# A change to a kernel

A Trainium2 kernel in raw Bass. Each change is traced through the code before it is run; then its result is given, and at the end why.

## The inputs

From the reference program:

~~~python
kernel_name = 'mk_conv_preact_d1_conv_nchw128_108dbe'
_drawn_inputs = setup_inputs
def setup_inputs(seed: int = 0):
    np.random.seed(seed)
    _w = jnp.asarray
    def _rec_inputs():
        import jax
        import jax.numpy as jnp
        _gk = jax.random.key(seed)
        x = -7.109e-05 + 0.9999 * jax.random.normal(jax.random.fold_in(_gk, 1), (8, 128, 256, 256), jnp.float32)
        return x
    x = _rec_inputs()
    def _L0_conv_setup():
        import jax, jax.numpy as jnp
        import numpy as np
        EPS = 1e-06
        key = jax.random.key(seed)
        kx, kw, kb = jax.random.split(key, 3)
        C = 128
        x = jax.random.normal(kx, (8, C, 256, 256), dtype=jnp.float32)
        W = jax.random.normal(kw, (C, C), dtype=jnp.float32) * (1.0 / np.sqrt(C))
        b = jax.random.normal(kb, (C,), dtype=jnp.float32) * 0.01
        return {'x': x, 'W': W, 'b': b}
    _L0_conv_all = _L0_conv_setup()
    _L0_conv_in = {k: v for k, v in _L0_conv_all.items() if k in ('W', 'b', )}
    del _L0_conv_all
    return {
        "x": x,
        "L0_conv_W": _L0_conv_in["W"],
        "L0_conv_b": _L0_conv_in["b"],
    }
def setup_inputs(seed=0):
    import zlib
    import numpy as np
    out = dict(_drawn_inputs(seed))
    spreads = {}
    factors = {'L0_conv_b': 8.0}
    for name, (base, spread) in spreads.items():
        noise = np.random.default_rng([zlib.crc32(name.encode()), seed]).standard_normal(out[name].shape)
        drawn = base * np.exp(spread * noise) if base else spread * noise
        out[name] = jnp.asarray(drawn.astype(out[name].dtype))
    for name, factor in factors.items():
        out[name] = (out[name] * factor).astype(out[name].dtype)
    return out
~~~

## The kernel

This version passes the check below.

~~~python
import numpy as np
import concourse.bass as bass
from concourse import mybir
from contextlib import ExitStack
F32 = mybir.dt.float32
BF16 = mybir.dt.bfloat16
ALU = mybir.AluOpType
ACT = mybir.ActivationFunctionType
AXIS_X = mybir.AxisListType.X
P = 128
GROUPS = 32
GN_EPS = 1e-5
NORM_EPS = 1e-6
TINY = 1e-30
SLOT = 1024
CHUNK = 128
TILES = 4
PARTS = SLOT // (TILES * CHUNK)
SPLIT = 4
ROWS = SPLIT * PARTS
BANK = 512
BUFFERS = 49
KEPT = 33
KEPT_FIRST = 8
KEPT_UNTIL = 42
PIVOT_STEP = 0
STATS_UNTIL = 58
STATS_DVE = 24
FIRST_DVE = 42
CHAIN_STEPS = 3
LAG_VAR = SPLIT
LAG_ROOT, LAG_FIT = LAG_VAR + 1, LAG_VAR + 2
LAG_SPREAD = LAG_VAR + CHAIN_STEPS
LAG_FACTOR = LAG_SPREAD + 1
LAG_OUT = LAG_SPREAD + 2
LAG_STORE = LAG_SPREAD + 3
NORM_LEAD = 1
LEAD = 3
STATS_LEAD = 2
STORE_STEPS = 1
DROP_STEPS = 2
LOAD_GAP = 0.62
CONST_COLS = {"group_avg": P, "sum_rows": ROWS * 32, "rows_bc": 1, "rows_c": 1, "norm_eps": 1}
def constants(channels):
    per = channels // GROUPS
    row = np.arange(P)
    piece = row % 32 // ROWS
    parts = {
        "group_avg": (row[:, None] // per == row[None] // per) / per,
        "sum_rows": np.tile(np.arange(32)[None] % ROWS == np.arange(ROWS)[:, None], (P, 1, 1)).reshape(P, -1),
        "rows_bc": ((piece == 1) | (piece == 2)).astype(np.float32)[:, None],
        "rows_c": (piece == 2).astype(np.float32)[:, None],
        "norm_eps": np.full((P, 1), NORM_EPS),
    }
    const = np.concatenate([parts[k].astype(np.float32) for k in CONST_COLS], axis=1)
    pick = np.zeros((P, ROWS, TILES), np.float32)
    for k in range(ROWS):
        for t in range(TILES):
            pick[(row // 32 == t) & (row % 32 % ROWS == k) & (piece < 3), k, t] = -0.5
    return const, pick.reshape(P, -1).astype(mybir.dt.np(BF16)), np.eye(P, dtype=np.float32)
def plan_statistics(slots, dve, until, free_phases):
    places = [t for t in range(until) if t % SPLIT in free_phases and t > PIVOT_STEP]
    begun = [(PIVOT_STEP, "dve", [PIVOT_STEP])]
    for d in range(dve - 1):
        step = places[d * len(places) // (dve - 1)]
        begun.append((step, "dve", [step]))
    passes = 2 * (slots - dve)
    at = [PIVOT_STEP + 1 + p * (until - PIVOT_STEP - 1) // passes for p in range(passes)]
    begun += [(at[p] + 0.5, "act", at[p:p + 2]) for p in range(0, passes, 2)]
    begun.sort()
    return Plan(begun)
class Places:
    def __init__(self, slots, kept, streamed, plan):
        self.slots = slots
        self.tenants = [[] for _ in range(BUFFERS)]
        drops = slots - len(kept)
        latest = {("stats", i): begin - STATS_LEAD for i, begin in enumerate(plan.begin)}
        latest.update({("stream", s): s - LEAD for s in streamed})
        begin = self.spaced(latest)
        span = {}
        for i in range(slots):
            if i < drops:
                span["stats", i] = begin["stats", i], plan.steps[i][-1] + DROP_STEPS
            else:
                span["stats", i] = begin["stats", i], slots + kept[i - drops] + LAG_STORE + STORE_STEPS
        for s in streamed:
            span["stream", s] = begin["stream", s], s + LAG_STORE + STORE_STEPS
        self.span = span
        self.buffer = {}
        for k in range(len(kept)):
            self.put(("stats", drops + k), k)
        for s in streamed:
            self.put(("stream", s), min(self.free("stream", s), key=lambda p: self.room(p, ("stream", s))[0]))
        for i in range(drops):
            self.put(("stats", i), max(self.free("stats", i), key=lambda p: min(self.room(p, ("stats", i)))))
        for p in range(BUFFERS):
            self.tenants[p].sort(key=lambda t: span[t][0] % slots)
    def spaced(self, latest):
        order = sorted(latest, key=lambda t: (latest[t], t))
        begin, after = dict(latest), latest[order[0]] + self.slots
        for _ in range(3):
            for tenant in reversed(order):
                begin[tenant] = after = min(latest[tenant], after - LOAD_GAP)
            after += self.slots
        return begin
    def put(self, tenant, p):
        self.buffer[tenant] = p
        self.tenants[p].append(tenant)
    def room(self, p, tenant):
        start, end = self.span[tenant]
        before, after = self.slots, self.slots
        for other in self.tenants[p]:
            o_start, o_end = self.span[other]
            gap = (o_start - start) % self.slots
            after = min(after, gap - (end - start))
            before = min(before, (self.slots - gap) % self.slots - (o_end - o_start))
        return before, after
    def free(self, kind, i):
        found = [p for p in range(BUFFERS) if min(self.room(p, (kind, i))) >= 0]
        assert found, (kind, i, self.span[kind, i])
        return found
    def turn(self, tenant, kind):
        same = sorted((t for t in self.tenants[self.buffer[tenant]] if t[0] == kind), key=lambda t: self.span[t][0])
        return same.index(tenant), len(same)
    def predecessors(self, tenant):
        mine = self.tenants[self.buffer[tenant]]
        at = mine.index(tenant)
        start = self.span[tenant][0]
        for k in range(1, len(mine) + 1):
            other = mine[at - k]
            o_start = self.span[other][0]
            yield other, -int((start - o_start) // self.slots) if other != tenant else 1
class Plan:
    def __init__(self, begun):
        self.engine = [engine for _, engine, _ in begun]
        self.begin = [steps[0] for _, _, steps in begun]
        self.steps = [steps for _, _, steps in begun]
        self.index = [self.engine[:i].count(e) for i, e in enumerate(self.engine)]
        self.bn_slots, self.act_slots = self.engine.count("dve"), self.engine.count("act")
    def at(self, step, engine):
        return [(i, p) for i, steps in enumerate(self.steps) if self.engine[i] == engine
                for p, t in enumerate(steps) if t == step]
def norm_gate_kernel(nc, x, w, bias, const, pick, ident, out):
    batches, _, pixels = x.shape
    slots = pixels // SLOT
    sets = slots // SPLIT
    others = KEPT - KEPT_FIRST
    kept_slots = list(range(KEPT_FIRST)) + [KEPT_FIRST + i * (KEPT_UNTIL - KEPT_FIRST) // others for i in range(others)]
    streamed_slots = [s for s in range(slots) if s not in kept_slots]
    drops = slots - KEPT
    assert slots * SLOT == pixels
    plan = plan_statistics(slots, STATS_DVE, STATS_UNTIL, range(3, SPLIT))
    first_plan = plan_statistics(slots, FIRST_DVE, STATS_UNTIL, range(SPLIT))
    assert len(plan.begin) == len(first_plan.begin) == slots
    places = Places(slots, kept_slots, streamed_slots, plan)
    def bn_before(n):
        return 0 if n == 0 else n * plan.bn_slots + (first_plan.bn_slots - plan.bn_slots)
    def act_before(n):
        if n == 0:
            return 0
        return n * (2 * plan.act_slots) + 2 * (first_plan.act_slots - plan.act_slots)
    with ExitStack() as ctx:
        def sb(name, shape, dt=F32):
            return ctx.enter_context(nc.sbuf_tensor(name, shape, dt))
        def ps(name, shape):
            return ctx.enter_context(nc.psum_tensor(name, shape, F32))
        def sem(name):
            return ctx.enter_context(nc.semaphore(name))
        tiles = sb("tiles", [P, BUFFERS, SLOT])
        squares = sb("squares", [P, 2, SLOT])
        scaled = sb("scaled", [P, 2, SLOT])
        unused = sb("unused", [P, 2, SLOT], mybir.dt.uint8)
        const_sb = sb("const_sb", [P, sum(CONST_COLS.values())])
        pick_sb = sb("pick_sb", [P, ROWS * TILES], BF16)
        w_t = sb("w_t", [P, P])
        bias_sb = sb("bias_sb", [P, 1])
        w_sum = sb("w_sum", [P, 1])
        bn = sb("bn", [P, 2 * plan.bn_slots, 6])
        act_sums = sb("act_sums", [P, 2, max(plan.act_slots, first_plan.act_slots)])
        gn = sb("gn", [P, 16])
        new_scalars = sb("new_scalars", [P, 4])
        norm_scalars = sb("norm_scalars", [P, 2])
        gate_shift = sb("gate_shift", [P, 1])
        out_shift = sb("out_shift", [P, 1])
        sum_sq = sb("sum_sq", [P, CHUNK])
        var = sb("var", [P, CHUNK])
        root = sb("root", [P, CHUNK])
        approx = sb("approx", [P, CHUNK])
        miss = sb("miss", [P, CHUNK])
        piece = sb("piece", [P, CHUNK], BF16)
        pieces = sb("pieces", [P, 2, CHUNK], BF16)
        factor = sum_sq
        sums_ps = ps("sums_ps", [P, 2, BANK // CHUNK, CHUNK])
        small_ps = sums_ps[:, 0, 0, 0:P]
        factor_ps = ps("factor_ps", [P, SLOT])
        proj_ps = ps("proj_ps", [P, 2, SLOT])
        at, col = {}, 0
        for name, n in CONST_COLS.items():
            at[name] = const_sb[:, col:col + n]
            col += n
        w_in = scaled[:, 0, 0:P]
        w_centred = scaled[:, 0, P:2 * P]
        ident_sb = scaled[:, 0, 2 * P:3 * P]
        bn_first = scaled[:, 1, 0:2 * first_plan.bn_slots * 6].rearrange("p (a b) -> p a b", b=6)
        neg_mean, inv_std, mean, gate_new = (new_scalars[:, i:i + 1] for i in range(4))
        consts_loaded = sem("consts_loaded")
        stats_loaded = [sem(f"stats_loaded{p}") for p in range(BUFFERS)]
        stream_loaded = {p: sem(f"stream_loaded{p}") for p in sorted({places.buffer["stream", s] for s in streamed_slots})}
        stored = [sem(f"stored{p}") for p in range(BUFFERS)]
        w_sum_ready = sem("w_sum_ready")
        w_centred_ready = sem("w_centred_ready")
        w_turned = sem("w_turned")
        w_ready = sem("w_ready")
        bn_done = sem("bn_done")
        act_done = sem("act_done")
        gn_step = sem("gn_step")
        group_mean_done = sem("group_mean_done")
        group_var_done = sem("group_var_done")
        gn_root_done = sem("gn_root_done")
        norm_scalars_set = sem("norm_scalars_set")
        gate_shift_set = sem("gate_shift_set")
        out_shift_set = sem("out_shift_set")
        normed = sem("normed")
        squared = sem("squared")
        summed = sem("summed")
        factors_spread = sem("factors_spread")
        scaled_done = sem("scaled_done")
        projected = sem("projected")
        gated = sem("gated")
        finished = sem("finished")
        sum_sq_done = sem("sum_sq_done")
        var_sum_done = sem("var_sum_done")
        var_done = sem("var_done")
        root_done = sem("root_done")
        root_sq_done = sem("root_sq_done")
        root_eps_done = sem("root_eps_done")
        approx_done = sem("approx_done")
        miss_done = sem("miss_done")
        miss_scaled = sem("miss_scaled")
        miss_squared = sem("miss_squared")
        factor_done = sem("factor_done")
        piece_a_done = sem("piece_a_done")
        rest_done = sem("rest_done")
        piece_b_done = sem("piece_b_done")
        pieces_done = sem("pieces_done")
        SUM_SQ_AFTER = 1
        GN_STEPS = 19
        GN_STEP = slots - 5
        def held_by(s):
            return places.buffer[("stats", drops + kept_slots.index(s)) if s in kept_slots else ("stream", s)]
        def place(s):
            return tiles[:, held_by(s), :]
        stores = [[s for s in range(slots) if held_by(s) == p] for p in range(BUFFERS)]
        def steps(own, before, nxt):
            return range(slots if own or nxt else LAG_STORE)
        def behind(step, lag, own, before, nxt=False):
            s = step - lag
            return s % slots if (before if s < 0 else own if s < slots else nxt) else None
        def set_behind(step, lag, b, own, before):
            if (step - lag) % SPLIT or behind(step, lag, own, before) is None:
                return None
            return b * sets + (step - lag) // SPLIT + 1
        def sums_of(s):
            return sums_ps[:, s // SPLIT % 2, 0:2, :]
        def wait_stats_data(eng, n, i):
            p = places.buffer["stats", i]
            turn, uses = places.turn(("stats", i), "stats")
            eng.wait_ge(stats_loaded[p], (n * uses + turn + 1) * 16)
            return tiles[:, p, :]
        def bn_of(of):
            return bn_first if of is first_plan else bn
        def pivot_of(of):
            return bn_of(of)[:, 0, 1:2]
        def over_periods(period, looks_ahead=False):
            for b in range(-1, batches + 1):
                ahead = {"more": b + 2 < batches} if looks_ahead else {}
                period(b, own=0 <= b < batches, before=b > 0, nxt=b + 1 < batches, **ahead)
        def columns(s):
            return slice(s * SLOT, (s + 1) * SLOT)
        def at_batch(array, b, s):
            return array[b, :, columns(s)]
        block = ctx.enter_context(nc.Block())
        @block.sync
        def _(sp):
            sp.dma_start(const_sb[:, :], const).then_inc(consts_loaded, 16)
            sp.dma_start(pick_sb[:, :], pick).then_inc(consts_loaded, 16)
            sp.dma_start(w_in, w).then_inc(consts_loaded, 16)
            sp.dma_start(ident_sb, ident).then_inc(consts_loaded, 16)
            sp.dma_start(bias_sb[:, :], bias).then_inc(consts_loaded, 16)
            def wait_item_done(n, i):
                of = first_plan if n == 0 else plan
                if of.engine[i] == "dve":
                    sp.wait_ge(bn_done, bn_before(n) + (of.index[i] + 1))
                else:
                    sp.wait_ge(act_done, act_before(n) + 2 * (of.index[i] + 1))
            def wait_buffer_free(tenant, b):
                for (kind, i), back in places.predecessors(tenant):
                    if 0 <= b - back + (kind == "stats") < batches:
                        break
                else:
                    return
                if kind == "stats" and i < drops:
                    wait_item_done(b - back + 1, i)
                else:
                    p = places.buffer[kind, i]
                    s = i if kind == "stream" else kept_slots[i - drops]
                    n = b - back if kind == "stream" else b - back + 1
                    sp.wait_ge(stored[p], (n * len(stores[p]) + stores[p].index(s) + 1) * 16)
            def load(tenant, b):
                kind, i = tenant
                p = places.buffer[tenant]
                wait_buffer_free(tenant, b)
                if kind == "stream":
                    sp.dma_start(tiles[:, p, :], at_batch(x, b, i)).then_inc(stream_loaded[p], 16)
                else:
                    s = streamed_slots[i] if i < drops else kept_slots[i - drops]
                    sp.dma_start(tiles[:, p, :], at_batch(x, b + 1, s)).then_inc(stats_loaded[p], 16)
            order = sorted(places.span, key=lambda t: (places.span[t][0], t))
            def period(b, own, before, nxt, more):
                for tenant in order:
                    start = places.span[tenant][0]
                    if (nxt if tenant[0] == "stats" else own) and (start >= 0 or not own):
                        load(tenant, b)
                for tenant in order:
                    start = places.span[tenant][0]
                    if start < 0 and (more if tenant[0] == "stats" else nxt):
                        load(tenant, b + 1)
            over_periods(period, looks_ahead=True)
            for p in range(BUFFERS):
                sp.wait_ge(stored[p], batches * len(stores[p]) * 16)
        @block.gpsimd
        def _(pool):
            def norm(b, step, s, own):
                batch = b if step + NORM_LEAD < slots else b + 1
                if s == 0:
                    pool.wait_ge(gn_step, (batch + 1) * GN_STEPS)
                    if own:
                        pool.wait_ge(normed, batch * slots)
                    nc.gpsimd.tensor_copy(norm_scalars[:, :], new_scalars[:, 0:2]).then_inc(norm_scalars_set, 1)
                    pool.wait_ge(norm_scalars_set, batch + 1)
                if s in streamed_slots:
                    turn, uses = places.turn(("stream", s), "stream")
                    pool.wait_ge(stream_loaded[held_by(s)], (batch * uses + turn + 1) * 16)
                nc.gpsimd.tensor_scalar(place(s), place(s), norm_scalars[:, 0:1], norm_scalars[:, 1:2],
                                        ALU.add, ALU.mult).then_inc(normed, 1)
            def finish(b, step, s, before):
                if s == 0:
                    if before:
                        pool.wait_ge(finished, b * slots)
                    nc.gpsimd.tensor_copy(out_shift[:, :], mean).then_inc(out_shift_set, 1)
                    pool.wait_ge(out_shift_set, b + 1)
                pool.wait_ge(gated, b * slots + step - LAG_OUT + 1)
                nc.gpsimd.tensor_scalar(place(s), place(s), 1.0, out_shift[:, 0:1],
                                        ALU.mult, ALU.add).then_inc(finished, 1)
            def correct(done):
                pool.wait_ge(approx_done, done)
                pool.wait_ge(miss_done, done)
                nc.gpsimd.tensor_tensor(miss[:, :], miss[:, :], approx[:, :], ALU.mult).then_inc(miss_scaled, 1)
                pool.wait_ge(miss_scaled, done)
                nc.gpsimd.tensor_tensor(miss[:, :], miss[:, :], approx[:, :], ALU.mult).then_inc(miss_squared, 1)
            def split_first(done):
                pool.wait_ge(piece_a_done, done)
                nc.gpsimd.tensor_tensor(factor[:, :], factor[:, :], piece[:, :], ALU.subtract).then_inc(rest_done, 1)
            def split_second(done, step):
                pool.wait_ge(piece_b_done, done)
                nc.gpsimd.tensor_tensor(pieces[:, (step - LAG_FIT) // SPLIT % 2, :], factor[:, :], piece[:, :],
                                        ALU.subtract).then_inc(pieces_done, 1)
            def period(b, own, before, nxt):
                for step in steps(own, before, nxt):
                    root_of = set_behind(step, LAG_ROOT, b, own, before)
                    fit_of = set_behind(step, LAG_FIT, b, own, before)
                    if (s := behind(step, -NORM_LEAD, own, before, nxt)) is not None:
                        norm(b, step, s, own)
                    if fit_of is not None:
                        split_first(fit_of)
                    if root_of is not None:
                        pool.wait_ge(root_sq_done, root_of)
                        nc.gpsimd.tensor_tensor(miss[:, :], var[:, :], miss[:, :], ALU.subtract).then_inc(miss_done, 1)
                        correct(root_of)
                    if (s := behind(step, LAG_OUT, own, before)) is not None:
                        finish(b, step, s, before)
                    if fit_of is not None:
                        split_second(fit_of, step)
            over_periods(period)
        @block.scalar
        def _(act):
            act.wait_ge(consts_loaded, 80)
            def statistics(n, step, of, count):
                for i, which in todo[:count]:
                    data = wait_stats_data(act, n, i)
                    a = of.index[i]
                    if a == 0 and which == 0:
                        act.wait_ge(bn_done, bn_before(n) + 1)
                    done = 2 * a + which
                    if n > 0 or done >= 2:
                        act.wait_ge(act_done, act_before(n) + (done - 1))
                    nc.scalar.activation(unused[:, which, :], data, (ACT.Identity, ACT.Square)[which], bias=pivot_of(of),
                                         scale=-1.0, accum_out=act_sums[:, which, a:a + 1]).then_inc(act_done, 1)
                del todo[:count]
            todo = []
            def period(b, own, before, nxt):
                of = plan if own else first_plan
                for step in steps(own, before, nxt):
                    if nxt:
                        todo.extend(of.at(step, "act"))
                    if own:
                        act.wait_ge(normed, b * slots + step + 1)
                        if before or step >= 2:
                            act.wait_ge(summed, b * slots + step - 1)
                        nc.scalar.activation(squares[:, step % 2, :], place(step), ACT.Square).then_inc(squared, 1)
                    if (done := set_behind(step, LAG_ROOT, b, own, before)) is not None:
                        act.wait_ge(var_done, done)
                        nc.scalar.activation(root[:, :], var[:, :], ACT.Sqrt).then_inc(root_done, 1)
                        act.wait_ge(root_done, done)
                        nc.scalar.add(approx[:, :], root[:, :], at["norm_eps"]).then_inc(root_eps_done, 1)
                        nc.scalar.activation(miss[:, :], root[:, :], ACT.Square).then_inc(root_sq_done, 1)
                    if (done := set_behind(step, LAG_FIT, b, own, before)) is not None:
                        act.wait_ge(factor_done, done)
                        nc.scalar.activation(piece[:, :], factor[:, :], ACT.Identity, scale=at["rows_bc"]).then_inc(piece_a_done, 1)
                        statistics(b + 1, step, of, 1)
                        act.wait_ge(rest_done, done)
                        nc.scalar.activation(piece[:, :], factor[:, :], ACT.Identity, scale=at["rows_c"]).then_inc(piece_b_done, 1)
                    if (done := set_behind(step, LAG_VAR, b, own, before)) is not None:
                        statistics(b + 1, step, of, SUM_SQ_AFTER)
                        act.wait_ge(summed, b * slots + step)
                        nc.scalar.activation(sum_sq[:, :], sums_of(step - LAG_VAR)[:, 0, :], ACT.Square).then_inc(sum_sq_done, 1)
                    statistics(b + 1, step, of, len(todo))
                    if nxt and step == GN_STEP + 3:
                        act.wait_ge(gn_step, (b + 1) * GN_STEPS + 12)
                        nc.scalar.activation(gn[:, 9:10], gn[:, 8:9], ACT.Sqrt).then_inc(gn_root_done, 1)
                    if (s := behind(step, LAG_STORE, own, before)) is not None:
                        act.wait_ge(finished, b * slots + step - LAG_STORE + 1)
                        b_of = b if step >= LAG_STORE else b - 1
                        act.dma_start(at_batch(out, b_of, s), place(s)).then_inc(stored[held_by(s)], 16)
            over_periods(period)
        @block.vector
        def _(dve):
            dve.wait_ge(consts_loaded, 80)
            nc.vector.reduce_sum(w_sum[:, :], w_in, AXIS_X).then_inc(w_sum_ready, 1)
            dve.wait_ge(w_sum_ready, 1)
            nc.vector.tensor_scalar(w_sum[:, :], w_sum[:, :], 1.0 / P, None, ALU.mult).then_inc(w_sum_ready, 1)
            dve.wait_ge(w_sum_ready, 2)
            nc.vector.tensor_scalar(w_centred, w_in, w_sum[:, 0:1], None, ALU.subtract).then_inc(w_centred_ready, 1)
            dve.wait_ge(w_turned, 1)
            nc.vector.tensor_copy(w_t[:, :], small_ps[:, 0:P]).then_inc(w_ready, 1)
            def gn_scalars(n, part, of):
                done = [(0, 9, 11, 12)[part]]
                def then(instruction):
                    done[0] += 1
                    instruction.then_inc(gn_step, 1)
                    dve.wait_ge(gn_step, n * GN_STEPS + done[0])
                def cell(i, m=1):
                    return gn[:, i:i + m]
                if part == 0:
                    total = slots * SLOT
                    bn_part = of.bn_slots / slots
                    dve.wait_ge(bn_done, bn_before(n) + of.bn_slots)
                    then(nc.vector.bn_aggr(cell(0, 2), bn_of(of)[:, 0:2 * of.bn_slots, :].rearrange("p a b -> p (a b)")))
                    dve.wait_ge(act_done, act_before(n) + 2 * of.act_slots)
                    then(nc.vector.reduce_sum(cell(2, 2), act_sums[:, :, 0:of.act_slots], AXIS_X))
                    then(nc.vector.tensor_scalar(cell(2, 2), cell(2, 2), 1.0 / total, None, ALU.mult))
                    then(nc.vector.tensor_scalar(cell(4), cell(0), pivot_of(of), None, ALU.subtract))
                    then(nc.vector.scalar_tensor_tensor(out=cell(5), in0=cell(4), scalar=cell(4), in1=cell(1),
                                                        op0=ALU.mult, op1=ALU.add))
                    then(nc.vector.scalar_tensor_tensor(out=cell(4), in0=cell(4), scalar=bn_part, in1=cell(2),
                                                        op0=ALU.mult, op1=ALU.subtract))
                    then(nc.vector.scalar_tensor_tensor(out=cell(5), in0=cell(5), scalar=bn_part, in1=cell(3),
                                                        op0=ALU.mult, op1=ALU.add))
                    then(nc.vector.scalar_tensor_tensor(out=cell(5), in0=cell(4), scalar=cell(4), in1=cell(5),
                                                        op0=ALU.mult, op1=ALU.subtract))
                    then(nc.vector.tensor_scalar(cell(6), cell(4), pivot_of(of), None, ALU.add))
                elif part == 1:
                    dve.wait_ge(group_mean_done, n + 1)
                    then(nc.vector.tensor_scalar(cell(7), cell(6), small_ps[:, 0:1], None, ALU.subtract))
                    then(nc.vector.scalar_tensor_tensor(out=cell(7), in0=cell(7), scalar=cell(7), in1=cell(5),
                                                        op0=ALU.mult, op1=ALU.subtract))
                elif part == 2:
                    dve.wait_ge(group_var_done, n + 1)
                    then(nc.vector.tensor_scalar(cell(8), small_ps[:, 1:2], 0.0, GN_EPS, ALU.max, ALU.add))
                else:
                    dve.wait_ge(gn_root_done, n + 1)
                    then(nc.vector.reciprocal(cell(10), cell(9)))
                    then(nc.vector.scalar_tensor_tensor(out=cell(11), in0=cell(8), scalar=cell(10), in1=cell(9),
                                                        op0=ALU.mult, op1=ALU.add))
                    then(nc.vector.tensor_scalar(cell(11), cell(11), 0.5, None, ALU.mult))
                    if n > 0:
                        dve.wait_ge(out_shift_set, n)
                    then(nc.vector.tensor_scalar(neg_mean, small_ps[:, 0:1], -1.0, None, ALU.mult))
                    then(nc.vector.tensor_copy(mean, small_ps[:, 0:1]))
                    then(nc.vector.tensor_scalar(gate_new, cell(11), bias_sb[:, 0:1], None, ALU.add))
                    then(nc.vector.reciprocal(inv_std, cell(11)))
                    assert done[0] == GN_STEPS
            def period(b, own, before, nxt):
                of = plan if own else first_plan
                for step in steps(own, before, nxt):
                    def scale():
                        if (s := behind(step, LAG_FACTOR, own, before)) is None:
                            return
                        count = b * slots + step - LAG_FACTOR
                        dve.wait_ge(factors_spread, count + 1)
                        if before or s >= 2:
                            dve.wait_ge(projected, count - 1)
                        nc.vector.tensor_tensor(scaled[:, s % 2, :], place(s), factor_ps[:, :], ALU.mult)\
                            .then_inc(scaled_done, 1)
                    def gate():
                        if (s := behind(step, LAG_OUT, own, before)) is None:
                            return
                        if s == 0:
                            if before:
                                dve.wait_ge(gated, b * slots)
                            nc.vector.tensor_copy(gate_shift[:, :], gate_new).then_inc(gate_shift_set, 1)
                            dve.wait_ge(gate_shift_set, b + 1)
                        dve.wait_ge(projected, b * slots + step - LAG_OUT + 1)
                        nc.vector.scalar_tensor_tensor(out=place(s), in0=proj_ps[:, s % 2, :], scalar=gate_shift[:, 0:1],
                                                       in1=place(s), op0=ALU.add, op1=ALU.mult).then_inc(gated, 1)
                    def var_of_sums(ready):
                        dve.wait_ge(sum_sq_done, ready)
                        nc.vector.scalar_tensor_tensor(out=var[:, :], in0=sum_sq[:, :], scalar=-1.0 / P,
                                                       in1=sums_of(step - LAG_VAR)[:, 1, :], op0=ALU.mult, op1=ALU.add)\
                            .then_inc(var_sum_done, 1)
                        dve.wait_ge(var_sum_done, ready)
                        nc.vector.tensor_scalar(var[:, :], var[:, :], TINY, 1.0 / (P - 1), ALU.max, ALU.mult)\
                            .then_inc(var_done, 1)
                    scale()
                    if nxt and step == GN_STEP + 3:
                        gn_scalars(b + 1, 2, of)
                    if (ready := set_behind(step, LAG_ROOT, b, own, before)) is not None:
                        dve.wait_ge(root_eps_done, ready)
                        nc.vector.reciprocal(approx[:, :], approx[:, :]).then_inc(approx_done, 1)
                    if (ready := set_behind(step, LAG_FIT, b, own, before)) is not None:
                        dve.wait_ge(miss_squared, ready)
                        nc.vector.scalar_tensor_tensor(out=factor[:, :], in0=miss[:, :], scalar=-2.0, in1=approx[:, :],
                                                       op0=ALU.add, op1=ALU.mult).then_inc(factor_done, 1)
                    gate()
                    if (ready := set_behind(step, LAG_VAR, b, own, before)) is not None:
                        var_of_sums(ready)
                    if nxt:
                        for i, _ in of.at(step, "dve"):
                            data = wait_stats_data(dve, b + 1, i)
                            j = 2 * of.index[i]
                            nc.vector.bn_stats(bn_of(of)[:, j, :], data[:, 0:BANK])
                            nc.vector.bn_stats(bn_of(of)[:, j + 1, :], data[:, BANK:SLOT]).then_inc(bn_done, 1)
                    if nxt and step == GN_STEP:
                        gn_scalars(b + 1, 0, of)
                    if nxt and step == GN_STEP + 2:
                        gn_scalars(b + 1, 1, of)
                    if nxt and step == GN_STEP + 3:
                        gn_scalars(b + 1, 3, of)
            over_periods(period)
        @block.tensor
        def _(pe):
            pe.wait_ge(consts_loaded, 80)
            pe.wait_ge(w_centred_ready, 1)
            nc.tensor.matmul(small_ps[:, 0:P], w_centred, ident_sb, start=True, stop=True).then_inc(w_turned, 1)
            pe.wait_ge(w_ready, 1)
            def chunk(h, t):
                first = (h * TILES + t) * CHUNK
                return slice(first, first + CHUNK)
            def spread(b, step, s):
                if s % SPLIT == 0:
                    pe.wait_ge(pieces_done, b * sets + (step - LAG_SPREAD) // SPLIT + 1)
                if step != LAG_SPREAD or b > 0:
                    pe.wait_ge(scaled_done, b * slots + step - LAG_SPREAD)
                for h in range(PARTS):
                    for t in range(TILES):
                        j = (s % SPLIT * PARTS + h) * TILES + t
                        mm = nc.tensor.matmul(factor_ps[:, chunk(h, t)], pick_sb[:, j:j + 1].to_broadcast([P, P]),
                                              pieces[:, s // SPLIT % 2, :], start=True, stop=True)
                mm.then_inc(factors_spread, 1)
            def sums(b, s, before):
                pe.wait_ge(squared, b * slots + s + 1)
                if s % SPLIT == 0 and (before or s >= 2 * SPLIT):
                    pe.wait_ge(var_sum_done, b * sets + s // SPLIT - 1)
                for which, data in enumerate((place(s), squares[:, s % 2, :])):
                    for h in range(PARTS):
                        k = s % SPLIT * PARTS + h
                        rows = at["sum_rows"][:, 32 * k:32 * k + 32]
                        for t in range(TILES):
                            mm = nc.tensor.matmul(sums_of(s)[32 * t:32 * t + 32, which, :], rows, data[:, chunk(h, t)],
                                                  start=(which == 0 and k == 0), stop=(which == 1 and k == ROWS - 1),
                                                  skip_group_check=True)
                mm.then_inc(summed, 1)
            def project(b, step, s):
                count = b * slots + step - LAG_FACTOR
                pe.wait_ge(scaled_done, count + 1)
                if step >= LAG_FACTOR + 2 or b > 0:
                    pe.wait_ge(gated, count - 1)
                for h in range(0, SLOT, BANK):
                    for q in range(0, P, 32):
                        mm = nc.tensor.matmul(proj_ps[q:q + 32, s % 2, h:h + BANK], w_t[:, q:q + 32],
                                              scaled[:, s % 2, h:h + BANK], start=True, stop=True)
                mm.then_inc(projected, 1)
            def period(b, own, before, nxt):
                for step in steps(own, before, nxt):
                    if nxt and step == GN_STEP + 2:
                        pe.wait_ge(gn_step, (b + 1) * GN_STEPS + 9)
                        if own:
                            pe.wait_ge(var_sum_done, b * sets + (sets - 1))
                        nc.tensor.matmul(small_ps[:, 0:1], at["group_avg"], gn[:, 6:7], start=True, stop=True)\
                            .then_inc(group_mean_done, 1)
                    if nxt and step == GN_STEP + 3:
                        pe.wait_ge(gn_step, (b + 1) * GN_STEPS + 11)
                        nc.tensor.matmul(small_ps[:, 1:2], at["group_avg"], gn[:, 7:8], start=True, stop=True)\
                            .then_inc(group_var_done, 1)
                    if (s := behind(step, LAG_SPREAD, own, before)) is not None:
                        spread(b, step, s)
                    if (s := behind(step, LAG_FACTOR, own, before)) is not None:
                        project(b, step, s)
                    if own:
                        sums(b, step, before)
            over_periods(period)
def kernel(x, L0_conv_W, L0_conv_b):
    import concourse.bacc as bacc
    from concourse.bass_utils import run_bass_kernel_spmd
    batches, channels, height, width = x.shape
    const, pick, ident = constants(channels)
    arrays = {
        "x": np.ascontiguousarray(x).reshape(batches, channels, height * width),
        "w": np.ascontiguousarray(L0_conv_W),
        "bias": np.ascontiguousarray(L0_conv_b).reshape(channels, 1),
        "const": const,
        "pick": pick,
        "ident": ident,
    }
    nc = bacc.Bacc("TRN2", target_bir_lowering=False, num_devices=1, dynamic_dma_scratch_size=1024)
    args = [nc.dram_tensor(k, a.shape, mybir.dt.from_np(a.dtype), kind="ExternalInput").ap() for k, a in arrays.items()]
    out = nc.dram_tensor("out", arrays["x"].shape, F32, kind="ExternalOutput").ap()
    norm_gate_kernel(nc, *args, out)
    result = run_bass_kernel_spmd(nc, [arrays], core_ids=[0])
    return result.results[0]["out"].reshape(x.shape)
~~~

## The check

Each version is built for the chip and then run in the instruction-level simulator with its race detector on. The run must end, and the outputs must be finite and agree with the reference within bounds. A version can fail by a data race, a semaphore race, a deadlock, NaN or inf, wrong values, a read of memory that it has not written, or a refusal by the build. The simulator fills memory that was never written with NaN and refuses most reads of bytes that still belong to an earlier tile.

## Change 1, to the kernel above

~~~diff
--- before.py
+++ after.py
@@ -262,6 +262,8 @@
             return b * sets + (step - lag) // SPLIT + 1
         def sums_of(s):
             return sums_ps[:, s // SPLIT % 2, 0:2, :]
+        def var_ps(s):
+            return sums_ps[:, s // SPLIT % 2, 2, :]
         def wait_stats_data(eng, n, i):
             p = places.buffer["stats", i]
             turn, uses = places.turn(("stats", i), "stats")
@@ -460,28 +462,22 @@
                     then(nc.vector.reduce_sum(cell(2, 2), act_sums[:, :, 0:of.act_slots], AXIS_X))
                     then(nc.vector.tensor_scalar(cell(2, 2), cell(2, 2), 1.0 / total, None, ALU.mult))
                     then(nc.vector.tensor_scalar(cell(4), cell(0), pivot_of(of), None, ALU.subtract))
-                    then(nc.vector.scalar_tensor_tensor(out=cell(5), in0=cell(4), scalar=cell(4), in1=cell(1),
-                                                        op0=ALU.mult, op1=ALU.add))
-                    then(nc.vector.scalar_tensor_tensor(out=cell(4), in0=cell(4), scalar=bn_part, in1=cell(2),
-                                                        op0=ALU.mult, op1=ALU.subtract))
-                    then(nc.vector.scalar_tensor_tensor(out=cell(5), in0=cell(5), scalar=bn_part, in1=cell(3),
-                                                        op0=ALU.mult, op1=ALU.add))
-                    then(nc.vector.scalar_tensor_tensor(out=cell(5), in0=cell(4), scalar=cell(4), in1=cell(5),
-                                                        op0=ALU.mult, op1=ALU.subtract))
+                    then(nc.vector.tensor_scalar(cell(5), cell(4), cell(4), cell(1), ALU.mult, ALU.add))
+                    then(nc.vector.tensor_scalar(cell(4), cell(4), bn_part, cell(2), ALU.mult, ALU.subtract))
+                    then(nc.vector.tensor_scalar(cell(5), cell(5), bn_part, cell(3), ALU.mult, ALU.add))
+                    then(nc.vector.tensor_scalar(cell(5), cell(4), cell(4), cell(5), ALU.mult, ALU.subtract))
                     then(nc.vector.tensor_scalar(cell(6), cell(4), pivot_of(of), None, ALU.add))
                 elif part == 1:
                     dve.wait_ge(group_mean_done, n + 1)
                     then(nc.vector.tensor_scalar(cell(7), cell(6), small_ps[:, 0:1], None, ALU.subtract))
-                    then(nc.vector.scalar_tensor_tensor(out=cell(7), in0=cell(7), scalar=cell(7), in1=cell(5),
-                                                        op0=ALU.mult, op1=ALU.subtract))
+                    then(nc.vector.tensor_scalar(cell(7), cell(7), cell(7), cell(5), ALU.mult, ALU.subtract))
                 elif part == 2:
                     dve.wait_ge(group_var_done, n + 1)
                     then(nc.vector.tensor_scalar(cell(8), small_ps[:, 1:2], 0.0, GN_EPS, ALU.max, ALU.add))
                 else:
                     dve.wait_ge(gn_root_done, n + 1)
                     then(nc.vector.reciprocal(cell(10), cell(9)))
-                    then(nc.vector.scalar_tensor_tensor(out=cell(11), in0=cell(8), scalar=cell(10), in1=cell(9),
-                                                        op0=ALU.mult, op1=ALU.add))
+                    then(nc.vector.tensor_scalar(cell(11), cell(8), cell(10), cell(9), ALU.mult, ALU.add))
                     then(nc.vector.tensor_scalar(cell(11), cell(11), 0.5, None, ALU.mult))
                     if n > 0:
                         dve.wait_ge(out_shift_set, n)
@@ -515,11 +511,11 @@
                                                        in1=place(s), op0=ALU.add, op1=ALU.mult).then_inc(gated, 1)
                     def var_of_sums(ready):
                         dve.wait_ge(sum_sq_done, ready)
-                        nc.vector.scalar_tensor_tensor(out=var[:, :], in0=sum_sq[:, :], scalar=-1.0 / P,
+                        nc.vector.scalar_tensor_tensor(out=var_ps(step - LAG_VAR), in0=sum_sq[:, :], scalar=-1.0 / P,
                                                        in1=sums_of(step - LAG_VAR)[:, 1, :], op0=ALU.mult, op1=ALU.add)\
                             .then_inc(var_sum_done, 1)
                         dve.wait_ge(var_sum_done, ready)
-                        nc.vector.tensor_scalar(var[:, :], var[:, :], TINY, 1.0 / (P - 1), ALU.max, ALU.mult)\
+                        nc.vector.tensor_scalar(var[:, :], var_ps(step - LAG_VAR), TINY, 1.0 / (P - 1), ALU.max, ALU.mult)\
                             .then_inc(var_done, 1)
                     scale()
                     if nxt and step == GN_STEP + 3:
@@ -570,7 +566,7 @@
             def sums(b, s, before):
                 pe.wait_ge(squared, b * slots + s + 1)
                 if s % SPLIT == 0 and (before or s >= 2 * SPLIT):
-                    pe.wait_ge(var_sum_done, b * sets + s // SPLIT - 1)
+                    pe.wait_ge(var_done, b * sets + s // SPLIT - 1)
                 for which, data in enumerate((place(s), squares[:, s % 2, :])):
                     for h in range(PARTS):
                         k = s % SPLIT * PARTS + h
@@ -595,7 +591,7 @@
                     if nxt and step == GN_STEP + 2:
                         pe.wait_ge(gn_step, (b + 1) * GN_STEPS + 9)
                         if own:
-                            pe.wait_ge(var_sum_done, b * sets + (sets - 1))
+                            pe.wait_ge(var_done, b * sets + (sets - 1))
                         nc.tensor.matmul(small_ps[:, 0:1], at["group_avg"], gn[:, 6:7], start=True, stop=True)\
                             .then_inc(group_mean_done, 1)
                     if nxt and step == GN_STEP + 3:
~~~

### Trace

1. The diff in order.
 - New helper `var_ps(s)` returns `sums_ps[:, s // SPLIT % 2, 2, :]`, 128 fp32 columns.
 - `gn_scalars` part 0: four `scalar_tensor_tensor` become `tensor_scalar` with a pointer as second scalar, on `gn` cells 1 to 5.
 - Part 1: one such change on cells 5 and 7. Part 3: one on cells 8 to 11.
 - `var_of_sums`: the first instruction writes `var_ps(step - LAG_VAR)` in PSUM, and the second reads it and writes `var` in SBUF.
 - PE `sums` waits on `var_done` in place of `var_sum_done`.
 - PE group mean matmul: the same exchange, value `b * sets + (sets - 1)`.

2. Place of `var_ps`. `sums_ps` is `[P, 2, BANK // CHUNK, CHUNK]` = [128, 2, 4, 128], which is 4096 bytes per partition, two banks. Index 2 covers columns 256 to 383 of a bank. `sums_of` takes `0:2`, columns 0 to 255, and `small_ps` takes columns 0 to 127 of bank 0. No bytes are shared, and no allocation grows: `factor_ps` takes 2 banks and `proj_ps` 4, so the total stays at 8.

3. Legality of the first instruction. Input `in0=sum_sq` is SBUF, `in1=sums_of(...)[:, 1, :]` is PSUM, and the output is PSUM fp32. The Trainium skill's PSUM page allows VectorE at most one tensor input from PSUM and requires 4-byte dtypes for writes. There is one PSUM input and the write is fp32. The second instruction has one PSUM input and immediate scalars. Both are admissible.

4. Who writes `var_ps` before its read? The first instruction writes all 128 partitions by 128 columns. Then `.then_inc(var_sum_done, 1)`, and `dve.wait_ge(var_sum_done, ready)` stands before the reader. For b=0, step 4: `ready` = 0 + 0 + 1 = 1, bank 0. Step 8: `ready` 2, bank 1. Step 60: `ready` 15, set 14, bank 0. Set 15 comes at step 0 of the next period: `behind` gives s = -4, admitted by `before`; `ready` = 16 + (-4)//4 + 1 = 16 for b=1. Bank: `step - LAG_VAR` = -4, -4 // 4 = -1, -1 % 2 = 1, and set 15 wrote bank 15 % 2 = 1. The negative index picks the right bank.

5. Can PE write a bank while the second DVE instruction still reads it? The reader now touches PSUM, so `var_sum_done` would no longer cover it. PE has `pe.wait_ge(var_done, b * sets + s // SPLIT - 1)`. For b=0, s=8: the value is 1, set 0 in bank 0, read finished. For s=60: 14, set 13 in bank 1, and set 15 goes into bank 1. For b=1, s=0: 15, set 14, bank 0. For b=1, s=4: 16, set 15, bank 1. For b=0, s=0 and 4 there is no earlier variance. At step 4 PE fills bank 1 while DVE uses bank 0. Each reuse follows the last DVE access of that bank.

6. Does ScalarE meet DVE in the bank? ACT reads `sums_of(step - LAG_VAR)[:, 0, :]` with `sum_sq_done`, and DVE waits for that before writing `var_ps`. ACT itself waits `summed >= b * slots + step`, which at b=0, step 4 is 4, all four slots of the set. Its next read of this bank requires a new set, which PE may only begin after `var_done`. ACT's later Sqrt reads `var`, which is still SBUF. No overlap remains.

7. Group matmuls on bank 0. At step 61, PE waits `var_done >= b*16 + 15`. Set 14 is count 15, the last bank 0 set of the batch. Set 15 occupies bank 1 in steps 60 to 63. The clearing caused by `start=True` therefore strikes bank 0 after both DVE instructions of set 14. The group variance matmul at step 62 follows `gn_step` + 11. The next sums in bank 0 await `squared`, behind `normed`, behind all 19 `gn_step` increments, so the DVE reads of `small_ps` are over. For b=-1 no variance has run and `if own` skips the wait.

8. Written bits. Could a DVE write in columns 256 to 383 disturb accumulation? The PSUM page says VectorE writes neither set nor clear bits, and no matmul targets those columns. The next `start` on a quadrant clears bits and not data, and comes after the read anyway. The set's own matmuls are complete before DVE writes, through `summed`.

9. Does the new PE wait make a cycle? `var_done` follows `var_sum_done` on DVE with only DVE's own wait between. At step 61 PE needs 15, produced at DVE step 60, before DVE's part 1, which waits for `group_mean_done`. Part 0 at step 59 precedes both and does not need this matmul. At s=8 PE needs DVE step 4, which depends on sums of slots 0 to 3 and earlier projections. No edge points forward. The increments of `var_done` come from DVE alone, one per set, so two waiting engines do no harm.

10. WAR on `var`. Its sole write is now the second instruction, later than before. Prior readers are ACT Sqrt and the Pool subtraction at step 5. Pool ends with `miss_squared`, which DVE waits for at step 6; its chain includes `root_sq_done`, which ACT issues after waiting `root_done` of the Sqrt. Set 1's write is at step 8, so this closes.

11. Arithmetic of the replaced instructions. The existing call `tensor_scalar(..., 0.0, GN_EPS, ALU.max, ALU.add)` shows (in op0 s1) op1 s2. Then cell5 = c4*c4 + c1; cell4 = c4*bn_part - c2; cell5 = c5*bn_part + c3; cell5 = c4*c4 - c5; cell7 = c7*c7 - c5; cell11 = c8*c10 + c9. Each equals the old form, operand order under subtract included.

12. Pointer scalars. The page on DVE operands says two pointer scalars must share a dtype: all are F32 cells of `gn`, [P,1]. An immediate beside a pointer (`bn_part`, `cell(2)`) is fp32. The VectorE page warns that a scalar pointer written by the previous instruction is read stale without a semaphore. `then` increments `gn_step` and waits for it after every instruction. `cell(9)` comes from ACT behind `gn_root_done`. Output aliasing a scalar, as in `cell(5)` and `cell(7)`, is one element per partition, and the value has to be used before the result exists.

13. Counts. Part 0 still has 9 calls, part 1 has 2, part 2 has 1 and part 3 has 7, totalling 19, so the PE and ACT thresholds +9, +11 and +12 hold. The final period (b = batches, 10 steps) only runs set 15's variance at step 0, and no PE wait follows it.

14. Weighing. The riskiest new access is the DVE read of `var_ps` in a bank that PE will refill. It is closed by `pe.wait_ge(var_done, b * sets + s // SPLIT - 1)` and, for the group mean, by the matching `var_done` wait. No fault was found in values, operands or ordering. The forecast is a pass, with small residual doubt about how the builder treats mixed immediate and pointer scalars.

Verdict before the run: it passes the check (chance of passing: 93 in 100).

### Result

The version passed the check. It also gave the right result on a Trainium2 chip.

## Why change 1 passed

A near version failed with a data race:

~~~text
PsumBankConflict: PSUM bank conflict (core 0): PE WRITE(sums_ps) and the earlier DVE READ(sums_ps) both use PSUM bank 0, partitions 0-31, and nothing orders them: the earlier instruction is DVE instruction #328 and engine PE is only synchronized with DVE instructions through #327.
[cut]
~~~

From that version to this one:

~~~diff
--- before.py
+++ after.py
@@ -567,5 +567,5 @@
                 pe.wait_ge(squared, b * slots + s + 1)
                 if s % SPLIT == 0 and (before or s >= 2 * SPLIT):
-                    pe.wait_ge(var_sum_done, b * sets + s // SPLIT - 1)
+                    pe.wait_ge(var_done, b * sets + s // SPLIT - 1)
                 for which, data in enumerate((place(s), squares[:, s % 2, :])):
                     for h in range(PARTS):
@@ -592,5 +592,5 @@
                         pe.wait_ge(gn_step, (b + 1) * GN_STEPS + 9)
                         if own:
-                            pe.wait_ge(var_sum_done, b * sets + (sets - 1))
+                            pe.wait_ge(var_done, b * sets + (sets - 1))
                         nc.tensor.matmul(small_ps[:, 0:1], at["group_avg"], gn[:, 6:7], start=True, stop=True)\
                             .then_inc(group_mean_done, 1)
~~~

The riskiest place is the reuse of a `sums_ps` bank. The second instruction of `var_of_sums` now reads `var_ps` in PSUM, in the bank where the set's sums stand. Before the change it read `var` in SBUF, so `var_sum_done` marked the last Vector access of that bank. Now only `var_done` does.

PE waits for `var_done` at `b * sets + s // SPLIT - 1` before refilling. At b=0, s=8 the value is 1, so set 0 has been fully read from bank 0. Before the group mean matmul, `b * sets + (sets - 1)` gives 15 at b=0, which is set 14, also bank 0.

The near version kept `var_sum_done` at both places. Its message names a PE write to `sums_ps` against DVE READ #328 in bank 0, with PE synchronized only through #327. Likely #327 is the instruction that increments `var_sum_done`, #328 the `tensor_scalar` after it, and the write the group mean matmul; the message does not identify them. Disjoint columns do not help: the PSUM page of the Trainium skill counts bank × quadrant.

The replaced `tensor_scalar` forms keep the arithmetic, and each waits on `gn_step`.

The trace in hindsight. The forecast was right. Step 7 decided it: before the group mean matmul PE's wait must cover the read of `var_ps`, and `var_done` does; step 5 finds the same for the sums matmuls. One false phrase, in step 13: "no PE wait follows it". In the final period PE still waits for `pieces_done` at step 3, for set 15's factor, and for `scaled_done` and `gated`; what is absent there is a wait on `var_done`. Step 12 rests partly on a guess, that an aliased scalar "has to be used before the result exists". The result settles that doubt, and the one in step 14 about mixing an immediate with a pointer scalar, for these instructions, in the check and on the chip.

To carry over. When an intermediate moves from SBUF into a PSUM bank that PE reuses, check that before each reuse PE's waits, with what follows from them, cover the last engine access of the bank, including reads of disjoint columns, and not only an earlier instruction.
